# A change to a kernel

A Trainium2 kernel in raw Bass. Each change is traced through the code before it is run; then its result is given, and at the end why.

## The inputs

From the reference program:

~~~python
kernel_name = 'mk_flamingo_gated_d2_seqx_r4_6a0ac6'
~~~

The reference program's inputs, by name, type and shape:

~~~text
x: float32 [8, 512, 256]
ctx_1024: float32 [8, 512, 256]
mask_Bx1xS2_if1: int32 [8, 1, 512]
g_xattn: float32 [2]
g_ffn: float32 [2]
L0_xattn_wq: float32 [256, 256]
L0_xattn_bq: float32 [256]
L0_xattn_wk: float32 [256, 256]
L0_xattn_bk: float32 [256]
L0_xattn_wv: float32 [256, 256]
L0_xattn_bv: float32 [256]
L0_xattn_wo: float32 [256, 256]
L0_xattn_bo: float32 [256]
L0_ffn_wg: float32 [256, 8]
L0_ffn_fc1_w: float32 [8, 1024, 256]
L0_ffn_fc1_b: float32 [8, 1024]
L0_ffn_fc2_w: float32 [8, 1024, 256]
L0_ffn_fc2_b: float32 [8, 256]
L0_ffn_ln_gamma: float32 [256]
L0_ffn_ln_beta: float32 [256]
L1_xattn_q_map: float32 [256, 256]
L1_xattn_k_map: float32 [256, 256]
L1_xattn_v_map: float32 [256, 256]
L1_xattn_output_map: float32 [256, 256]
L1_ffn_weight: float32 [256, 256]
L1_ffn_bias: float32 [256]
~~~

## The kernel

This version passes the check below. Parts that the changes do not touch are left out, as marked.

~~~python
from contextlib import ExitStack
import concourse.bass as bass
from concourse import mybir
F32 = mybir.dt.float32
FP8 = mybir.dt.float8e4
BF16 = mybir.dt.bfloat16
F32R = mybir.dt.float32r
I32 = mybir.dt.int32
ACT = mybir.ActivationFunctionType
ALU = mybir.AluOpType
AX = mybir.AxisListType
ds = bass.ds
P = 128
B, SEQ, D = 8, 512, 256
TPB = SEQ // P
NT = B * TPB
N = B * SEQ
KD = D // P
# ... lines 19 to 27 left out
TILES = CHUNK // P
# ... lines 29 to 31 left out
HALF = P // 2
# ... lines 33 to 73 left out
def build(nc, a, out, stop=99):
    ctx = ExitStack()
    with ctx:
        S = Shared()
        S.nc, S.a, S.out, S.w = nc, a, out, {}
        S.sem = lambda name: ctx.enter_context(nc.semaphore(name))
        S.stage_sems, S.sems_ctx = [], ExitStack()
# ... lines 81 to 85 left out
        S.X = sb("X", [P, NT, D])
        S.BIG = sb("BIG", [P, NT, D])
        S.ident = sb("ident", [P, P])
        S.identb = sb("identb", [P, P], BF16)
        S.onesb = sb("onesb", [P, P], BF16)
        S.triu = sb("triu", [P, P], BF16)
        S.rank8 = sb("rank8", [P, E])
        S.half = sb("half", [P, TPB])
        S.tg = sb("tg", [P, 4])
        S.w0 = sb("w0", [P, 4, KD, D])
# ... lines 96 to 104 left out
        S.b1T = sb("b1T", [P, E * KF])
        S.idx = sb("idx", [P, 2, NT])
        S.gate = sb("gate", [P, 2, NT])
        S.logit = sb("logit", [P, NT, E])
        S.slot_get = sb("slot_get", [P, SLOTS], I32)
        S.slot_put = sb("slot_put", [P, SLOTS], I32)
        S.amax = sb("amax", [P, B - 1 + TPB])
        S.wscale, S.wrscale = sb("wscale", [P, 1]), sb("wrscale", [P, 1])
        S.wquant = sb("wquant", [P, KD, D], BF16)
        S.qs = [dram(f"qs{l}", (H, 2, DH, N)) for l in range(2)]
        S.ks = [dram(f"ks{l}", (H, 2, DH, N)) for l in range(2)]
        S.key_centre = [dram(f"key_centre{l}", (8, N)) for l in range(2)]
        S.query_centre = dram("query_centre", (8, SEQ))
        S.outs = [dram(f"outs{l}", (B * G, HG, 32, SEQ)) for l in range(2)]
        S.normed = dram("normed", (N, D))
        S.ytok = dram("ytok", (E * CAP + 2 * N, D))
# ... lines 121 to 138 left out
    S.stage_sems = []
def centre_rows(S):
    rows = S.BIG[0:B, 6 * TPB:8 * TPB, :].bitcast(F32R).rearrange("b (n t) d -> b n (t d)", n=4)
    return rows[:, 0:2, :], rows[:, 2, :], rows[:, 3, :]
def mask_buffer(S, b):
    first = 5 * TPB + (b % 2) * KD
    return S.BIG[:, first:first + KD, :].bitcast(I32).rearrange("p t d -> p (t d)")
def load_mask(S, e, b):
    e.dma_start(mask_buffer(S, b), S.a["mask_Bx1xS2_if1"][b, :, :].broadcast_to([P, SEQ])).then_inc(S.ld_m[b % 2], 16)
def context_buffer(S, b):
    return S.BIG[:, (b % 2) * TPB:(b % 2 + 1) * TPB, :]
def load_context(S, e, b, count):
    e.dma_start(context_buffer(S, b), S.a["ctx_1024"][ds(b, 1), :, :].rearrange("o (t p) c -> p (o t) c", p=P)).then_inc(count, 16)
def load_tokens(S, e, b0, b1, count):
    e.dma_start(S.X[:, b0 * TPB:b1 * TPB, :], S.a["x"][b0:b1, :, :].rearrange("b (t p) c -> p (b t) c", p=P)).then_inc(count, 16)
class Norm:
    def __init__(self, S, sb, sem, n="", sets=2):
        self.S, self.sets = S, sets
# ... lines 157 to 171 left out
    def power(self, e, b, j):
        if past((b + 1) * TPB):
            e.wait_ge(self.agg, (b + 1) * TPB)
        e.tensor_scalar(self.var[j][:, :], self.mv[j][:, :, 1], 1e-5, None, ALU.add).then_inc(self.vard, 1)
# ... lines 176 to 196 left out
    def activate(self, e, b, src, dst, on_gpsimd=True):
# ... lines 198 to 200 left out
        for t in range(TPB):
            e.activation(dst[:, t, :], src[:, t, :], ACT.Identity, bias=self.shift[j][:, t:t + 1],
                         scale=self.rstd[j][:, t:t + 1]).then_inc(self.normed, 1)
# ... lines 204 to 219 left out
        self.S, self.l, self.ctx = S, l, ExitStack()
# ... lines 221 to 254 left out
def max_products(e, banks, q, k, i):
    t, p = i // 2, i % 2
    for hh in range(2):
        at = slice(HALF * hh, HALF * (hh + 1))
        mm = e.matmul(banks[hh], q[at, p, t * P:(t + 1) * P], k[at, p, :], start=True, stop=True)
    return mm
def take_maxima(e, nmax, pair, i):
    t, p = i // 2, i % 2
    return e.tensor_reduce(nmax[:, :].rearrange("p (x y t) -> p x y t", x=2, y=2)[:, :, p, t], pair[:, :, :],
                           AX.X, ALU.max, negate=True)
def take_maxima_apart(e, nmax, banks, i):
    t, p = i // 2, i % 2
    for hh in range(2):
        last = e.tensor_reduce(nmax[:, :].rearrange("p (x y t) -> p x y t", x=2, y=2)[:, hh, p, t:t + 1], banks[hh],
                               AX.X, ALU.max, negate=True)
# ... lines 270 to 306 left out
def load_group(S, l, e, n, q, k, count, which):
    b, g = n // G, n % G
    at = slice(b * SEQ, (b + 1) * SEQ)
    lo, hi = CENTRE
    moves = [(k[lo:hi, :, :], S.key_centre[l][:, at].rearrange("s (o t) -> s o t", o=1).broadcast_to([hi - lo, 2, SEQ])),
             (q[lo:hi, :, :], S.query_centre[:, :].rearrange("s (o t) -> s o t", o=1).broadcast_to([hi - lo, 2, SEQ]))]
    for hh in range(2):
        r, heads = FIRST_ROW[hh], slice(g * HG + hh, (g + 1) * HG, 2)
        moves += [(k[r:r + 2 * DH, :, :], S.ks[l][heads, 0:2, :, at].rearrange("h s d t -> (s d) h t")),
                  (q[r + DH:r + 3 * DH, :, :], S.qs[l][heads, 0:2, :, at].rearrange("h s d t -> (s d) h t")),
                  (k[r + 2 * DH:r + 3 * DH, :, :], S.ks[l][heads, 0, :, at].rearrange("h d t -> d h t")),
                  (q[r:r + DH, :, :], S.qs[l][heads, 0, :, at].rearrange("h d t -> d h t"))]
# ... lines 319 to 329 left out
class Projection:
# ... lines 331 to 334 left out
    def cut_high(self, e, b, evictions):
# ... lines 336 to 338 left out
        e.activation(self.parts[b % self.depth][HI], self.full[:, :, :], ACT.Copy).then_inc(self.high, 1)
# ... lines 340 to 370 left out
def project(S):
    nc, a = S.nc, S.a
    S.values = values = Values(S, 0)
    S.inputs = inputs = Inputs(S, 0)
    ctx, sb, ps, sem = scope(S, "p")
    with ctx:
        cT = [sb(f"cT{p}", [P, KD, SEQ], F32R) for p in ("hi", "lo")]
        hn = S.BIG[:, 2 * TPB:3 * TPB, :]
        hT = [sb(f"hT{p}", [P, KD, SEQ], F32R) for p in ("hi", "lo")]
        mb = S.BIG[:, 4 * TPB:4 * TPB + KD, :].rearrange("p t d -> p (t d)")
# ... lines 381 to 389 left out
        full = S.BIG[:, 3 * TPB:4 * TPB, :].rearrange("p (k t) d -> p k (t d)", k=KD)
# ... lines 391 to 396 left out
        S.ld_c, S.ld_x = [sem(f"first_c{j}") for j in range(2)], [sem(f"ld_x{j}") for j in range(3)]
        S.ld_m, S.ld_small = [sem(f"ld_m{j}") for j in range(2)], sem("ld_small")
# ... lines 399 to 402 left out
        ld, st = sem("ld"), sem("st")
# ... lines 404 to 423 left out
        with nc.Block() as block:
            @block.sync
            def _(e):
# ... lines 427 to 446 left out
                for l, rows in ((0, mparts), (1, both(mzero))):
                    for r in (0, 6):
                        e.dma_start(S.key_centre[l][r:r + 2, :].rearrange("s (b t) -> b s t", b=B), rows.bitcast(F32)).then_inc(st, 16)
                    for r in (2, 4):
                        e.dma_start(S.key_centre[l][r:r + 2, :].rearrange("s (b t) -> b s t", b=B), both(mone).bitcast(F32)).then_inc(st, 16)
                for r, rows in ((0, mone), (2, mzero), (4, mzero), (6, mone)):
                    e.dma_start(S.query_centre[r:r + 2, :], rows[0:2, :].bitcast(F32)).then_inc(st, 16)
                for b in range(B):
                    if b == 2:
                        inputs.wait_first_stored(e)
                        e.wait_ge(st, 16 * 12)
# ... lines 458 to 572 left out
            def _(e):
                load_weight(e, 2, "L0_xattn_wv", ld_raw["v0"])
                load_weight(e, 0, "L0_xattn_wq", ld_raw["q0"])
                def high_weight(n, j):
                    e.wait_ge(tr, n + 1)
                    if j == "v0":
                        e.activation(w[j][HI], columns(pw[j]), ACT.Copy).then_inc(whi, 1)
                    else:
                        e.activation(dims_first(w[j][HI], True), dims_first(columns(pw[j]), False), ACT.Copy,
                                     scale=0.25 if j == "q0" else 1.0).then_inc(whi, 1)
                def high_context(b):
# ... lines 584 to 586 left out
                    e.activation(cT[HI][:, :, :], pC[:, :, :], ACT.Copy).then_inc(high_c, 1)
                def high_tokens(b):
# ... lines 589 to 591 left out
                    e.activation(hT[HI][:, :, :], pH[:, :, :], ACT.Copy).then_inc(high_h, 1)
                def normalise(b):
                    if b:
                        e.wait_ge(turned_h, b)
                    nb.activate(e, b, S.X[:, tiles(b), :], hn)
# ... lines 597 to 608 left out
                e.activation(bq4[:, :], S.w["bq"][:, :], ACT.Copy, scale=0.25).then_inc(one, 1)
                e.wait_ge(one, 1)
                normalise(0)
                for b in range(B):
# ... lines 613 to 617 left out
                    e.activation(values.of(b), by_head(as_tokens(v0_bank(b))), ACT.Copy).then_inc(v_taken, 1)
# ... lines 619 to 625 left out
                e.activation(S.w["wo0"], columns(pw["o0"]), ACT.Copy).then_inc(ev, 1)
                e.activation(S.b1T[:, :], pb, ACT.Copy).then_inc(ev, 1)
# ... lines 628 to 630 left out
            def _(e):
# ... lines 632 to 636 left out
                def stats(b):
# ... lines 638 to 641 left out
                    nb.stats(e, b, b % 2, S.X[:, tiles(b), :])
                def low_queries(b):
                    hi, lo = q0.parts[b % 2]
                    for t in range(KD):
                        e.wait_ge(q0.high, b * KD + t + 1)
                        e.scalar_tensor_tensor(out=lo[:, t, :], in0=q0_bank(b)[:, t, :], scalar=bq4[:, t:t + 1], in1=hi[:, t, :],
                                               op0=ALU.add, op1=ALU.subtract).then_inc(q0.low, 1)
# ... lines 649 to 671 left out
                e.tensor_scalar(mf[:, 0, :], mi, 0.0, -1.0, ALU.not_equal, ALU.add).then_inc(c.up(), 1)
# ... lines 673 to 686 left out
                for b in range(B):
# ... lines 688 to 694 left out
                    for t in range(KD):
                        e.scalar_tensor_tensor(out=k0.full[:, t, :], in0=k0_bank(b)[:, t, :], scalar=S.w["bk"][:, t:t + 1],
                                               in1=mb[:, :], op0=ALU.add, op1=ALU.mult).then_inc(k0.taken, 1)
# ... lines 698 to 717 left out
                e.tensor_tensor(S.w["bo_b"][:, :], S.w["bo_b"][:, :], pv, ALU.add).then_inc(widened, 1)
def out_rows(S, b, g):
    r, kd = (g % 2) * HALF, g // 2
    return S.BIG[r:r + HALF, b * TPB + kd * KD:b * TPB + (kd + 1) * KD, :].rearrange("p t d -> p (t d)")
def attended(S, b, k, t):
    return S.BIG[:, b * TPB + k * KD:b * TPB + (k + 1) * KD, :].rearrange("p t d -> p (t d)")[:, t * P:(t + 1) * P]
# ... lines 724 to 726 left out
class Division:
    ROWS = slice(0, EARLY_BATCHES * H), slice(EARLY_BATCHES * H, B * H)
    def __init__(self, S, l):
        self.S, self.ctx = S, ExitStack()
# ... lines 731 to 735 left out
        self.inverted, self.high, self.low, self.picked, self.spread, self.scaled = (
            S.sem(f"d{l}_{x}") for x in ("inverted", "high", "low", "picked", "spread", "scaled"))
# ... lines 738 to 744 left out
    def cut_high(self, e, part):
        e.wait_ge(self.inverted, part + 1)
        e.activation(self.parts[HI][self.ROWS[part], :], self.rec[self.ROWS[part], :], ACT.Copy).then_inc(self.high, 1)
# ... lines 748 to 754 left out
    def scale(self, e, src, b, k):
        rows = self.S.BIG[:, b * TPB + k * KD:b * TPB + (k + 1) * KD, :].rearrange("p t d -> p (t d)")
        e.wait_ge(self.spread, b * KD + k + 1)
        e.tensor_tensor(rows, rows, src[:, :], ALU.mult).then_inc(self.scaled, 1)
    def spread_rows(self, e, out, b, k):
# ... lines 760 to 764 left out
        rows = self.ROWS[EARLY] if b < EARLY_BATCHES else slice(0, P)
# ... lines 766 to 770 left out
def attention(S, l):
    nc = S.nc
    S.division = division = Division(S, l)
# ... lines 774 to 777 left out
    with ctx:
# ... lines 779 to 815 left out
        with nc.Block() as block:
# ... lines 817 to 851 left out
            def _(e):
# ... lines 853 to 871 left out
                for n in range(NG):
# ... lines 873 to 878 left out
                    if l == 0 and n % G == 1:
                        x = S.X[:, tiles(n // G), :]
                        e.tensor_tensor(x, x, over_tiles(S.w["bo_b"]), ALU.add).then_inc(added, 1)
# ... lines 882 to 885 left out
            def _(e):
# ... lines 887 to 891 left out
                def score_unit(n, i):
# ... lines 893 to 895 left out
                    for hh in range(2):
                        at = slice(HALF * hh, HALF * (hh + 1))
                        mm = e.matmul(score_bank(n * U + i, hh), k[j][at, p, t * P:(t + 1) * P], q[j][at, p, :],
                                      start=True, stop=True)
                    mm.then_inc(scored, 1)
                def values(n, t, half):
# ... lines 902 to 905 left out
                    at = slice(half * D, (half + 1) * D)
                    for h in range(HG):
                        mm = e.matmul(pout[32 * h:32 * h + VW, at], v[:, b * TPB + t, g * HG + h, :], pexp[t][:, h, at],
# ... lines 909 to 943 left out
            def _(e):
                def take_outputs(n):
# ... lines 946 to 948 left out
                    e.activation(osb[n % 2][:, :], pout[:, :], ACT.Copy).then_inc(taken, 1)
# ... lines 950 to 962 left out
            def _(e):
# ... lines 964 to 978 left out
                def quantise_weight():
# ... lines 980 to 997 left out
                    e.tensor_tensor(wa[:, :, :], wv[:, :, :], wm[:, :, :], ALU.add).then_inc(c.up(), 1)
# ... lines 999 to 1011 left out
                for b in range(SCALED_AHEAD):
                    for kd in range(KD):
                        division.scale(e, spread_bank(b, kd), b, kd)
def tiles(b):
    return ds(b * TPB, TPB)
# ... lines 1017 to 1033 left out
def route(S):
    nc, division = S.nc, S.division
    ctx, sb, ps, sem = scope(S, "r")
    with ctx:
# ... lines 1038 to 1041 left out
        pY = [ps(f"pY{j}", [P, TPB, D]) for j in range(2)]
# ... lines 1043 to 1047 left out
        yd, upd, trh, hte, hte_late, ld = (sem(x) for x in ("yd", "upd", "trh", "hte", "hte_late", "ld"))
        LAST_OUTPUT, ON_VECTOR = B - SCALED_AHEAD - 1, B - 2
        def turned(b):
            late = b - LAST_OUTPUT - 2
            return pH if late < 0 else pY[late % 2][:, :, :].rearrange("p t d -> p (t d)").rearrange("p (k q) -> p k q", k=KD)
# ... lines 1053 to 1057 left out
        with nc.Block() as block:
            @block.tensor
            def _(e):
                def spread(b, k):
                    e.wait_ge(division.scaled, b * KD + k)
                    division.spread_rows(e, pD, b, k)
                def output(b):
                    e.wait_ge(division.scaled, (b + 1) * KD)
                    if b >= 2:
                        e.wait_ge(upd, b - 1)
                    output_product(e, S, pY[b % 2], b, S.w["wo0"]).then_inc(yd, 1)
                def turn_normed(b):
# ... lines 1070 to 1075 left out
                    turn(e, S, turned(b), S.BIG[:, tiles(b), :]).then_inc(trh, 1)
                def logits(b):
# ... lines 1078 to 1081 left out
                    apply_weight(e, pL[:, tiles(b), :], hT[b % 2], S.w["wg"]).then_inc(ld, 1)
# ... lines 1083 to 1101 left out
            def _(e):
                def copy(out, src):
                    return e.activation(out, src, ACT.Copy)
                def normalise(b):
                    nb.activate(e, b, S.X[:, tiles(b), :], S.BIG[:, tiles(b), :])
# ... lines 1107 to 1115 left out
            def _(e):
# ... lines 1117 to 1120 left out
                for b in range(B):
                    nb.wait(e, b)
                    e.dma_start(S.normed[b * SEQ:(b + 1) * SEQ, :].rearrange("(t p) d -> p t d", p=P),
                                S.BIG[:, tiles(b), :]).then_inc(kept, 16)
# ... lines 1125 to 1132 left out
            def _(e):
                for i in range(B):
                    x = S.X[:, tiles(i), :]
                    e.wait_ge(yd, i + 1)
                    e.scalar_tensor_tensor(out=x, in0=pY[i % 2][:, :, :], scalar=S.tg[:, 0:1], in1=x,
                                           op0=ALU.mult, op1=ALU.add).then_inc(upd, 1)
                    if i and i + SCALED_AHEAD - 1 < B:
                        division.scale(e, pD, i + SCALED_AHEAD - 1, 1)
# ... lines 1141 to 1149 left out
                    if i + SCALED_AHEAD < B:
                        division.scale(e, pD, i + SCALED_AHEAD, 0)
# ... lines 1152 to 1154 left out
                e.tensor_reduce(lmax[:, :], pL[:, :, :], AX.X, ALU.max).then_inc(greatest, 1)
# ... lines 1156 to 1161 left out
def place(S):
# ... lines 1163 to 1166 left out
    S.fc = fc = ExpertWeights(S)
    S.gathered = [S.sem(f"e_gathered{j}") for j in range(2)]
    with ctx:
        onehot = sb("onehot", [P, 2, NT, E], BF16)
        loc = sb("loc", [P, 2, NT, E])
        sel, keep, at, t2, t3, c0, c1, place_of, key = (sb(x, [P, 2, NT]) for x in (
            "sel", "keep", "at", "t2", "t3", "c0", "c1", "place_of", "key"))
# ... lines 1174 to 1191 left out
        earlier, totals = sb("earlier", [P, NT], BF16), sb("totals", [P, 2 * E], BF16)
        before = sb("before", [P, 2, NT, E], BF16)
# ... lines 1194 to 1199 left out
        first_part = lambda w: (slice(None), w // 2, slice((w % 2) * 4 * P, ((w % 2) * 4 + 4) * P))
        quarter = lambda qq: (qq // 2, slice(qq % 2 * QT, (qq % 2 + 1) * QT))
        with nc.Block() as block:
# ... lines 1203 to 1231 left out
            def _(e):
                e.activation(ex[:, :, :], S.logit[:, :, :], ACT.Exp).then_inc(scalar_done, 1)
                e.wait_ge(ramps, 5)
                e.activation(tile_of[:, :, :], tile_ids[:, :].rearrange("p (t o) -> p t o", o=1).broadcast_to([P, NT, SLOTS]), ACT.Copy
                             ).then_inc(scalar_done, 1)
                for w in ("gamma_b", "beta_b"):
                    e.activation(S.w[w][:, :], S.w[w][:, :], ACT.Copy, scale=S.tg[:, 2:3])
                for w in range(fc.GROUPS):
                    e.wait_ge(fc.trw, w + 1)
                    e.activation(fc.w1T[0][HI][first_part(w)], first_turned[w][:, :, :], ACT.Copy).then_inc(fc.wte, 1)
                e.wait_ge(tabled, KEYED)
                for qq in range(QUARTERS):
# ... lines 1244 to 1246 left out
                    for src, wide, n in ((key, key_wide, SLOTS), (c0, c0_wide, P)):
                        v = src[:, kk, t]
                        e.activation(wide[qq % 2][:, :, :], v.rearrange("p (t o) -> p t o", o=1).broadcast_to(
                            [P, QT, n]), ACT.Copy).then_inc(scalar_done, 1)
                e.wait_ge(fc.ldw2, 16)
                for w in range(fc.GROUPS):
                    e.activation(fc.w2[0][:, 2 * w:2 * w + 2, HI, :], fc.raw[:, 2 * w:2 * w + 2, :], ACT.Copy).then_inc(fc.w2e, 1)
            @block.vector
            def _(e):
# ... lines 1256 to 1267 left out
                e.tensor_reduce(topr[:, 0, :], rank[:, :, :], AX.X, ALU.max).then_inc(c.up(), 1)
# ... lines 1269 to 1272 left out
                e.scalar_tensor_tensor(out=rest[:, :, :], in0=onehot[:, 0, :, :], scalar=-2.0, in1=ex[:, :, :],
                                       op0=ALU.mult, op1=ALU.add).then_inc(c.up(), 1)
                done()
                e.tensor_reduce(top[:, 1, :], rest[:, :, :], AX.X, ALU.max).then_inc(c.up(), 1)
# ... lines 1277 to 1281 left out
                e.tensor_reduce(topr[:, 1, :], rank[:, :, :], AX.X, ALU.max).then_inc(c.up(), 1)
# ... lines 1283 to 1291 left out
                e.tensor_reduce(top[:, 0, :], ex[:, :, :], AX.X, ALU.max).then_inc(c.up(), 1)
# ... lines 1293 to 1297 left out
                e.tensor_tensor(before[0:NT, 1, :, :], before[0:NT, 1, :, :], over_tile(totals[0:NT, 0:E]), ALU.add
                                ).then_inc(prefixed, 1)
                e.tensor_scalar(S.idx[:, :, :], topr[:, :, :], -1.0, float(E), ALU.mult, ALU.add).then_inc(c.up(), 1)
                e.tensor_reduce(lsum[:, :], ex[:, :, :], AX.X, ALU.add).then_inc(c.up(), 1)
# ... lines 1302 to 1304 left out
                e.tensor_reduce(sel[:, :, :], loc[:, :, :, :], AX.X, ALU.add).then_inc(c.up(), 1)
                done()
                e.tensor_scalar(t2[:, :, :], sel[:, :, :], 1.0 / P, -(P + 1) / (2.0 * P), ALU.mult, ALU.add).then_inc(c.up(), 1)
                e.tensor_scalar(at[:, :, :], sel[:, :, :], -1.0, None, ALU.add).then_inc(c.up(), 1)
                e.tensor_scalar(keep[:, :, :], sel[:, :, :], float(CAP + 1), None, ALU.is_lt).then_inc(c.up(), 1)
                done()
                e.tensor_scalar(t3[:, :, :], t2[:, :, :], 1.5 * 2.0 ** 23, None, ALU.add).then_inc(c.up(), 1)
                done()
                e.tensor_scalar(c1[:, :, :], t3[:, :, :], -1.5 * 2.0 ** 23, None, ALU.add).then_inc(c.up(), 1)
                done()
                e.scalar_tensor_tensor(out=place_of[:, :, :], in0=S.idx[:, :, :], scalar=float(CAP // P), in1=c1[:, :, :],
                                       op0=ALU.mult, op1=ALU.add).then_inc(c.up(), 1)
                e.scalar_tensor_tensor(out=c0[:, :, :], in0=c1[:, :, :], scalar=-float(P), in1=at[:, :, :],
                                       op0=ALU.mult, op1=ALU.add).then_inc(c.up(), 1)
                done()
                e.scalar_tensor_tensor(out=key[:, :, :], in0=place_of[:, :, :], scalar=1.0, in1=keep[:, :, :],
                                       op0=ALU.add, op1=ALU.mult).then_inc(tabled, 1)
# ... lines 1322 to 1326 left out
                e.tensor_tensor(gs[:, :], score[:, 0, :], score[:, 1, :], ALU.add).then_inc(c.up(), 1)
# ... lines 1328 to 1359 left out
                e.scalar_tensor_tensor(out=token[:, :], in0=held[:, :], scalar=float(P), in1=pS[:, 1, :],
                                       op0=ALU.mult, op1=ALU.add).then_inc(c.up(), 1)
# ... lines 1362 to 1366 left out
                e.tensor_tensor(lost[:, :], lost[:, :], second[:, :], ALU.add).then_inc(c.up(), 1)
                e.wait_ge(c.sem, c.k - 1)
                e.scalar_tensor_tensor(out=spare[:, :], in0=second[:, :], scalar=-(N - P) / P, in1=spare[:, :],
                                       op0=ALU.mult, op1=ALU.add).then_inc(c.up(), 1)
                e.wait_ge(c.sem, c.k - 1)
                e.scalar_tensor_tensor(out=S.slot_get[:, :], in0=token[:, :], scalar=-float(P), in1=lost[:, :],
                                       op0=ALU.add, op1=ALU.add).then_inc(c.up(), 1)
                e.wait_ge(c.sem, c.k - 1)
                e.scalar_tensor_tensor(out=S.slot_put[:, :], in0=token[:, :], scalar=float(E * CAP - P), in1=spare[:, :],
                                       op0=ALU.add, op1=ALU.add).then_inc(c.up(), 1)
# ... lines 1377 to 1394 left out
    S.sems_ctx = ExitStack()
# ... lines 1396 to 1403 left out
class ExpertWeights:
    GROUPS = 4
    def __init__(self, S):
        self.S, self.ctx = S, ExitStack()
# ... lines 1408 to 1445 left out
    def cut_fc2_low(self, e, n, x, w):
        m, at = n * self.GROUPS + w, slice(2 * w, 2 * w + 2)
        e.wait_ge(self.w2e, 2 * m + 1)
        e.tensor_tensor(self.w2[x][:, at, LO, :], self.raw[:, at, :], self.w2[x][:, at, HI, :], ALU.subtract).then_inc(self.w2e, 1)
    def cut_fc2(self, e, n, x, w):
# ... lines 1451 to 1453 left out
        at = slice(2 * w, 2 * w + 2)
        cut(e, self.w2[x][:, at, HI, :], self.w2[x][:, at, LO, :], self.raw[:, at, :], self.w2e,
# ... lines 1456 to 1463 left out
def experts(S):
    nc, a = S.nc, S.a
    ctx, sb, ps, sem = scope(S, "e")
    with ctx:
# ... lines 1468 to 1475 left out
        pY = [ps(f"pY{t}", [P, 2, D]) for t in range(TILES)]
        ldb = sem("ldb")
        S.first_context = sem("first_context")
# ... lines 1479 to 1482 left out
        S.yst = yst = sem("yst", keep=True)
# ... lines 1484 to 1491 left out
        turn_bank = lambda m, g: turned[:, :, :] if m or not g else pY[g][:, :, :].rearrange("p o d -> p (o d)").rearrange(
            "p (j q) -> p j q", q=P)
        with nc.Block() as block:
# ... lines 1495 to 1509 left out
            def _(e):
# ... lines 1511 to 1536 left out
                def output_tile(s, t):
                    f, x = s % KF, s // KF // NCH % 2
                    token = slice(t * P, (t + 1) * P)
                    e.matmul(pY[t][:, :, :], hid[s % 3][HI][:, token], w2[x][:, f, :, :], start=(f == 0), stop=False)
                    mm = e.matmul(pY[t][:, HI, :], hid[s % 3][LO][:, token], w2[x][:, f, HI, :],
# ... lines 1542 to 1578 left out
            def _(e):
                for s in range(STEPS):
# ... lines 1581 to 1595 left out
                    e.activation(hid[s % 3][HI][:, :], full[s % 2][:, :], ACT.Copy).then_inc(hi, 1)
            @block.vector
            def _(e):
# ... lines 1599 to 1604 left out
                def take_output(m):
                    def first(t):
                        e.wait_ge(down, m * TILES + t + 1)
                        e.tensor_tensor(y[:, t, :], pY[t][:, LO, :], b2[:, :], ALU.add).then_inc(summed, 1)
# ... lines 1609 to 1612 left out
                    for t in range(TILES):
# ... lines 1614 to 1616 left out
                        e.tensor_tensor(y[:, t, :], pY[t][:, HI, :], y[:, t, :], ALU.add).then_inc(ye, 1)
# ... lines 1618 to 1640 left out
            def _(e):
# ... lines 1642 to 1644 left out
                for m in range(CHUNKS):
                    if m < B:
                        x = S.X[:, tiles(m), :]
                        e.tensor_tensor(x, x, over_tiles(S.w["beta_b"]), ALU.add).then_inc(shifted, 1)
# ... lines 1649 to 1659 left out
        last = e.matmul(out[:, t, :], w[:, k, t * P:(t + 1) * P], src[:, k, :], start=(k == 0), stop=(k == KD - 1))
# ... lines 1661 to 1663 left out
        last = project_column(e, out, w, src, t)
    return last
def combine(S):
    nc = S.nc
    S.values = values = Values(S, 1)
    S.inputs = inputs = Inputs(S, 1)
    ctx, sb, ps, sem = scope(S, "c")
    with ctx:
        last = EARLY_GROUPS - 1
# ... lines 1673 to 1694 left out
        with nc.Block() as block:
# ... lines 1696 to 1729 left out
            def _(e):
# ... lines 1731 to 1737 left out
                for b in range(B):
                    x, acc = S.X[:, tiles(b), :], S.BIG[:, tiles(b), :]
                    for kk in range(2):
                        e.wait_ge(got[b % 2][kk], 16 * (b // 2 + 1))
                        for t in range(TPB):
                            e.scalar_tensor_tensor(out=acc[:, t, :], in0=yg[b % 2][:, kk, t, :],
                                                   scalar=S.gate[:, kk, ds(b * TPB + t, 1)], in1=acc[:, t, :],
                                                   op0=ALU.mult, op1=ALU.add).then_inc(added, 1)
# ... lines 1746 to 1753 left out
                    for t in range(TPB):
                        e.scalar_tensor_tensor(out=x[:, t, :], in0=acc[:, t, :], scalar=nb1.rstd[0][:, t:t + 1], in1=x[:, t, :],
                                               op0=ALU.mult, op1=ALU.add).then_inc(upd, 1)
# ... lines 1757 to 1826 left out
            def _(e):
                def take_context(b):
# ... lines 1829 to 1831 left out
                    e.activation(cT[b % 2][:, :, :], pC[:, :, :], ACT.Copy).then_inc(taken_c, 1)
                def take_keys(b):
# ... lines 1834 to 1836 left out
                    e.activation(k1.full[:, :, :], pK[:, :, :], ACT.Copy).then_inc(k1.taken, 1)
                    k1.cut_high(e, b, 1)
                def take_values(b):
                    e.wait_ge(v_done, b + 1)
                    e.activation(values.of(b), by_head(as_tokens(pK)), ACT.Copy).then_inc(v_taken, 1)
                def normalise(b):
# ... lines 1843 to 1845 left out
                    for t in range(TPB):
                        e.activation(hn[:, t, :], S.X[:, b * TPB + t, :], ACT.Identity, bias=shift[b % 2][:, t:t + 1],
                                     scale=nb2.rstd[b % 2][:, t:t + 1]).then_inc(nb2.normed, 1)
                def take_turned(b):
# ... lines 1850 to 1852 left out
                    e.activation(hT[:, :, :], pH[:, :, :], ACT.Copy).then_inc(hte, 1)
                def high_queries(b):
# ... lines 1855 to 1857 left out
                    e.activation(q1[b % 2][HI], pQ[:, :, :], ACT.Copy, scale=0.25).then_inc(q_high, 1)
# ... lines 1859 to 1904 left out
def add_bias(S, e, b):
    x = S.X[:, tiles(b), :]
    return e.tensor_tensor(x, x, over_tiles(S.w["fb_b"]), ALU.add)
def merge(S):
    nc, division = S.nc, S.division
    ctx, sb, ps, sem = scope(S, "m")
    with ctx:
        nb = Norm(S, sb, sem)
        nb.use_shift(sb, sem)
        pY = [ps(f"pY{j}", [P, TPB, D]) for j in range(2)]
        pD = [ps(f"pD{j}", [P, SEQ]) for j in range(KD)]
        pW = ps("pW", [P, KD, D], BF16)
        yd, upd, late, wtr, wte = (sem(x) for x in ("yd", "upd", "late", "wtr", "wte"))
        with nc.Block() as block:
            @block.tensor
            def _(e):
                def spread(b):
                    for k in range(KD):
                        if b > SCALED_AHEAD:
                            e.wait_ge(division.scaled, (b - 1) * KD + k + 1)
                        division.spread_rows(e, pD[k], b, k)
                def output(b):
                    e.wait_ge(division.scaled, (b + 1) * KD)
                    if b >= 2:
                        e.wait_ge(upd, b - 1)
                    output_product(e, S, pY[b % 2], b, S.w["wo1"]).then_inc(yd, 1)
# ... lines 1931 to 1933 left out
                        last = e.transpose(pW[:, k, t * P:(t + 1) * P], S.wquant[:, t, k * P:(k + 1) * P], S.identb[:, :])
                last.then_inc(wtr, 1)
                for b in range(B):
                    if b:
                        output(b)
                    if b + SCALED_AHEAD < B:
                        spread(b + SCALED_AHEAD)
            @block.scalar
            def _(e):
                e.wait_ge(wtr, 1)
                e.activation(quantised_weight(S), pW[:, :, :], ACT.Copy).then_inc(wte, 1)
                e.activation(S.w["fb_b"][:, :], S.w["fb_b"][:, :], ACT.Copy, scale=S.tg[:, 3:4])
                for b in range(B):
                    if b == B - 1:
                        e.wait_ge(late, 2)
                    nb.activate(e, b, S.X[:, tiles(b), :], S.BIG[:, tiles(b), :], b < B - 1)
                    if b == 0:
                        division.cut_high(e, LATE)
            @block.gpsimd
            def _(e):
                for b in range(B - 1):
                    nb.power_and_shift(e, b)
                    if b:
                        nb.wait(e, b - 1)
                        add_bias(S, e, b - 1)
                nb.wait(e, B - 3)
                e.wait_ge(late, 1)
                e.tensor_tensor(nb.rstd[(B - 1) % 2][:, :], nb.var[(B - 1) % 2][:, :], S.half[:, :], ALU.pow).then_inc(nb.powed, 1)
                nb.wait(e, B - 2)
                e.wait_ge(late, 2)
                add_bias(S, e, B - 2)
            @block.vector
            def _(e):
                def scale(b):
                    for k in range(KD):
                        division.scale(e, pD[k], b, k)
                def update(b):
                    x = S.X[:, tiles(b), :]
                    e.wait_ge(yd, b + 1)
                    e.scalar_tensor_tensor(out=x, in0=pY[b % 2][:, :, :], scalar=S.tg[:, 1:2], in1=x, op0=ALU.mult,
                                           op1=ALU.add).then_inc(upd, 1)
                    e.wait_ge(upd, b + 1)
                    if b >= 2:
                        nb.wait(e, b - 2)
                    nb.stats(e, b, b % 2, x)
                def greatest(b):
                    nb.wait(e, b)
                    e.tensor_reduce(S.amax[:, b:b + 1], S.BIG[:, tiles(b), :], AX.XY, ALU.max,
                                    apply_absolute_value=True)
                def last_variance():
                    j = (B - 1) % 2
                    e.wait_ge(nb.agg, B * TPB)
                    e.tensor_scalar(nb.var[j][:, :], nb.mv[j][:, :, 1], 1e-5, None, ALU.add).then_inc(late, 1)
                def last_shift():
                    j = (B - 1) % 2
                    e.wait_ge(nb.powed, B)
                    e.scalar_tensor_tensor(out=nb.shift[j][:, :], in0=nb.mv[j][:, :, 0], scalar=-1.0, in1=nb.rstd[j][:, :],
                                           op0=ALU.mult, op1=ALU.mult).then_inc(late, 1)
                def last_greatest():
                    for t in range(TPB):
                        n = (B - 1) * TPB + t
                        e.wait_ge(nb.normed, n + 1)
                        e.tensor_reduce(S.amax[:, B - 1 + t:B + t], S.BIG[:, n, :], AX.X, ALU.max,
                                        apply_absolute_value=True)
                for b in range(B):
                    update(b)
                    if b == 0:
                        division.invert(e, LATE)
                    if b == 1:
                        division.cut_low(e, LATE)
                    if b + SCALED_AHEAD < B:
                        scale(b + SCALED_AHEAD)
                    if b == B - 1:
                        last_variance()
                    if b:
                        greatest(b - 1)
                    if b == B - 1:
                        last_shift()
                last_greatest()
    S.division.ctx.close()
# ... lines 2014 to 2019 stand in the diff
    with ctx:
        am, scale, rscale, inv1, inv = (sb(x, [P, 1]) for x in ("am", "scale", "rscale", "inv1", "inv"))
        top, kept, rec, factor, ones = sb("top", [1, 1]), sb("kept", [1, 1]), sb("rec", [1, 1]), sb("factor", [1, 1]), sb("ones", [1, P])
        v = [sb(f"v{j}", [P, TPB, D]) for j in range(3)]
        near, halved, half_near = ([sb(f"{x}{j}", [P, TPB, D], FP8) for j in range(3)] for x in ("near", "halved", "half_near"))
        once, twice, minus_twice = (sb(x, [P, P], FP8) for x in ("once", "twice", "minus_twice"))
        vqT = [sb(f"vqT{j}", [P, KD, SEQ], BF16) for j in range(2)]
        o = [sb(f"o{j}", [P, TPB, D]) for j in range(2)]
        wqT = quantised_weight(S)
        pV = [ps(f"pV{j}", [P, KD, SEQ]) for j in range(2)]
        pY = [ps(f"pY{j}", [P, TPB, D]) for j in range(2)]
        pA, pB = pY[0][0:1, 0, 0:P], pY[1][:, 0, 0:1]
        turned, factored, oned = sem("turned"), sem("factored"), sem("oned")
        MOST, FACTOR, SCALE, INVERSE = 1, 5, 6, 9
        scaled, cut_near, cut_half, half_done, signed = (sem(x) for x in ("scaled", "cut_near", "cut_half", "half_done", "signed"))
        trv, vte, yd, fin = (sem(x) for x in ("trv", "vte", "yd", "fin"))
        st = [sem(f"st{j}") for j in range(2)]
        with nc.Block() as block:
# ... lines 2038 to 2048 stand in the diff
                for b in range(BIASED_EARLY, B):
# ... lines 2050 to 2105 stand in the diff
                e.wait_ge(factored, FACTOR)
                e.matmul(pB, ones[:, :], factor[:, :], start=True, stop=True).then_inc(turned, 1)
                e.wait_ge(signed, 3)
                turn_rounded(0)
                e.wait_ge(factored, SCALE)
                output(0)
                turn_rounded(1)
                for b in range(1, B):
                    if b + 1 < B:
                        turn_rounded(b + 1)
                    output(b)
# ... lines 2117 to 2138 stand in the diff
                e.tensor_reduce(top[:, :], pA, AX.X, ALU.max).then_inc(c.up(), 1)
                e.wait_ge(c.sem, c.k)
                e.tensor_scalar(kept[:, :], top[:, :], 1e-12, None, ALU.max).then_inc(c.up(), 1)
                e.wait_ge(c.sem, c.k)
                e.reciprocal(rec[:, :], kept[:, :]).then_inc(c.up(), 1)
                e.wait_ge(c.sem, c.k)
                e.tensor_scalar(factor[:, :], rec[:, :], FP8_MAX, None, ALU.mult).then_inc(c.up(), 1)
                e.wait_ge(turned, 2)
                e.tensor_copy(scale[:, :], pB).then_inc(c.up(), 1)
                e.wait_ge(c.sem, c.k)
                e.reciprocal(rscale[:, :], scale[:, :]).then_inc(c.up(), 1)
                e.wait_ge(c.sem, c.k)
                e.tensor_tensor(inv1[:, :], rscale[:, :], S.wrscale[:, :], ALU.mult).then_inc(c.up(), 1)
                e.wait_ge(c.sem, c.k)
                e.tensor_tensor(inv[:, :], inv1[:, :], S.tg[:, 3:4], ALU.mult).then_inc(c.up(), 1)
                near_part(0)
                half_near_part(0)
                near_part(1)
                half_near_part(1)
                e.wait_ge(factored, INVERSE)
                for b in range(2, B + 2):
                    if b < B:
                        near_part(b)
                        half_near_part(b)
                    if b - 2 >= BIASED_EARLY:
                        e.wait_ge(oned, b - BIASED_EARLY)
                    output(b - 2)
_INS = ['x', 'ctx_1024', 'mask_Bx1xS2_if1', 'g_xattn', 'g_ffn', 'L0_xattn_wq', 'L0_xattn_bq', 'L0_xattn_wk',
        'L0_xattn_bk', 'L0_xattn_wv', 'L0_xattn_bv', 'L0_xattn_wo', 'L0_xattn_bo', 'L0_ffn_wg', 'L0_ffn_fc1_w',
        'L0_ffn_fc1_b', 'L0_ffn_fc2_w', 'L0_ffn_fc2_b', 'L0_ffn_ln_gamma', 'L0_ffn_ln_beta', 'L1_xattn_q_map',
        'L1_xattn_k_map', 'L1_xattn_v_map', 'L1_xattn_output_map', 'L1_ffn_weight', 'L1_ffn_bias']
def kernel(**inputs):
    import numpy as _np
    import concourse.bacc as _bacc
    from concourse import mybir as _mybir
    from concourse.bass_utils import run_bass_kernel_spmd as _run
    nc = _bacc.Bacc("TRN2", target_bir_lowering=False, num_devices=1)
    arrays, args = {}, {}
    for name in _INS:
        v = _np.ascontiguousarray(inputs[name])
        arrays[f"in_{name}"] = v
        args[name] = nc.dram_tensor(f"in_{name}", v.shape, _mybir.dt.from_np(v.dtype), kind="ExternalInput").ap()
    out = nc.dram_tensor("out_x", (B, SEQ, D), _mybir.dt.float32, kind="ExternalOutput").ap()
    build(nc, args, out)
    r = _run(nc, [arrays], core_ids=[0])
    return r.results[0]["out_x"]
~~~

## The check

Each version is built for the chip and then run in the instruction-level simulator with its race detector on. The run must end, and the outputs must be finite and agree with the reference within bounds. A version can fail by a data race, a semaphore race, a deadlock, NaN or inf, wrong values, a read of memory that it has not written, or a refusal by the build. The simulator fills memory that was never written with NaN and refuses most reads of bytes that still belong to an earlier tile.

## Change 1, to the kernel above

~~~diff
--- before.py
+++ after.py
@@ -2014,6 +2014,19 @@
     S.inputs.ctx.close()
     S.values.ctx.close()
 EIGHTH = 128.0
+def pieces(b):
+    return 2 if b in (0, B - 1) else 1
+def upto(b, n=None):
+    return sum(pieces(x) for x in range(b)) + (pieces(b) if n is None else n)
+def piece_tiles(b, n):
+    width = TPB // pieces(b)
+    return range(n * width, (n + 1) * width)
+def piece(v, b, n):
+    t = piece_tiles(b, n)
+    return v[:, t[0]:t[-1] + 1, :]
+def turned_piece(v, b, n):
+    t = piece_tiles(b, n)
+    return v[:, :, t[0] * P:(t[-1] + 1) * P]
 def quantise(S):
     nc = S.nc
     ctx, sb, ps, sem = scope(S, "q")
@@ -2038,11 +2051,12 @@
             @block.sync
             def _(e):
                 for b in range(B):
-                    e.wait_ge(fin, b + 1)
-                    e.dma_start(S.out[b:b + 1, :, :].rearrange("o (t p) d -> p (o t) d", p=P),
-                                o[b % 2][:, :, :]).then_inc(st[b % 2], 16)
+                    for n in range(pieces(b)):
+                        e.wait_ge(fin, upto(b, n + 1))
+                        e.dma_start(piece(S.out[b:b + 1, :, :].rearrange("o (t p) d -> p (o t) d", p=P), b, n),
+                                    piece(o[b % 2], b, n)).then_inc(st[b % 2], 16)
                 for j in range(2):
-                    e.wait_ge(st[j], 16 * (B // 2))
+                    e.wait_ge(st[j], 16 * (B // 2 + 1))
             @block.gpsimd
             def _(e):
                 e.memset(ones[:, :], 1.0).then_inc(oned, 1)
@@ -2050,56 +2064,64 @@
                     add_bias(S, e, b).then_inc(oned, 1)
             @block.scalar
             def _(e):
-                def scale_rows(b):
+                def scale_rows(b, n):
                     if b >= 3:
-                        e.wait_ge(cut_near, b - 2)
-                    e.activation(v[b % 3][:, :, :], S.BIG[:, tiles(b), :], ACT.Copy, scale=scale[:, 0:1]).then_inc(scaled, 1)
-                def halve(b):
-                    e.wait_ge(scaled, b + 1)
+                        e.wait_ge(cut_near, upto(b - 3))
+                    e.activation(piece(v[b % 3], b, n), piece(S.BIG[:, tiles(b), :], b, n), ACT.Copy, scale=scale[:, 0:1]
+                                 ).then_inc(scaled, 1)
+                def halve(b, n):
+                    e.wait_ge(scaled, upto(b, n + 1))
                     if b >= 3:
-                        e.wait_ge(trv, b - 2)
-                    e.activation(halved[b % 3][:, :, :], v[b % 3][:, :, :], ACT.Copy, scale=0.5, saturate=False).then_inc(half_done, 1)
+                        e.wait_ge(trv, upto(b - 3))
+                    e.activation(piece(halved[b % 3], b, n), piece(v[b % 3], b, n), ACT.Copy, scale=0.5, saturate=False
+                                 ).then_inc(half_done, 1)
                 def take_turned(b):
-                    e.wait_ge(trv, b + 1)
-                    if b >= 2:
-                        e.wait_ge(yd, b - 1)
-                    e.activation(vqT[b % 2][:, :, :], pV[b % 2][:, :, :], ACT.Copy).then_inc(vte, 1)
+                    for n in range(pieces(b)):
+                        e.wait_ge(trv, upto(b, n + 1))
+                        if b >= 2:
+                            e.wait_ge(yd, upto(b - 2))
+                        e.activation(turned_piece(vqT[b % 2], b, n), turned_piece(pV[b % 2], b, n), ACT.Copy).then_inc(vte, 1)
                 for out, times in ((once, 1.0), (twice, 2.0), (minus_twice, -2.0)):
                     e.activation(out[:, :], S.identb[:, :], ACT.Copy, scale=times, saturate=False).then_inc(signed, 1)
                 e.wait_ge(factored, SCALE)
                 for b in range(2):
-                    scale_rows(b)
-                    halve(b)
+                    for n in range(pieces(b)):
+                        scale_rows(b, n)
+                        halve(b, n)
                 for b in range(B):
                     if b + 2 < B:
-                        scale_rows(b + 2)
+                        for n in range(pieces(b + 2)):
+                            scale_rows(b + 2, n)
                     take_turned(b)
                     if b + 2 < B:
-                        halve(b + 2)
+                        for n in range(pieces(b + 2)):
+                            halve(b + 2, n)
             @block.tensor
             def _(e):
                 def turn_rounded(b):
                     j = b % 3
-                    e.wait_ge(cut_near, b + 1)
-                    e.wait_ge(cut_half, b + 1)
-                    if b >= 2:
-                        e.wait_ge(vte, b - 1)
-                    for k in range(KD):
-                        for t in range(TPB):
-                            out, at = pV[b % 2][:, k, t * P:(t + 1) * P], slice(k * P, (k + 1) * P)
-                            e.matmul(out, near[j][:, t, at], once[:, :], start=True, stop=False)
-                            e.matmul(out, halved[j][:, t, at], twice[:, :], start=False, stop=False)
-                            last = e.matmul(out, half_near[j][:, t, at], minus_twice[:, :], start=False, stop=True)
-                    last.then_inc(trv, 1)
+                    for n in range(pieces(b)):
+                        e.wait_ge(cut_near, upto(b, n + 1))
+                        e.wait_ge(cut_half, upto(b, n + 1))
+                        if b >= 2:
+                            e.wait_ge(vte, upto(b - 2))
+                        for k in range(KD):
+                            for t in piece_tiles(b, n):
+                                out, at = pV[b % 2][:, k, t * P:(t + 1) * P], slice(k * P, (k + 1) * P)
+                                e.matmul(out, near[j][:, t, at], once[:, :], start=True, stop=False)
+                                e.matmul(out, halved[j][:, t, at], twice[:, :], start=False, stop=False)
+                                last = e.matmul(out, half_near[j][:, t, at], minus_twice[:, :], start=False, stop=True)
+                        last.then_inc(trv, 1)
                 def output(b):
-                    e.wait_ge(vte, b + 1)
-                    if b >= 2:
-                        e.wait_ge(fin, b - 1)
-                    for t in range(TPB):
-                        for k in range(KD):
-                            last = e.matmul(pY[b % 2][:, t, :], vqT[b % 2][:, k, t * P:(t + 1) * P], wqT[:, k, :], start=(k == 0),
-                                            stop=(k == KD - 1))
-                    last.then_inc(yd, 1)
+                    for n in range(pieces(b)):
+                        e.wait_ge(vte, upto(b, n + 1))
+                        if b >= 2:
+                            e.wait_ge(fin, upto(b - 2))
+                        for t in piece_tiles(b, n):
+                            for k in range(KD):
+                                last = e.matmul(pY[b % 2][:, t, :], vqT[b % 2][:, k, t * P:(t + 1) * P], wqT[:, k, :], start=(k == 0),
+                                                stop=(k == KD - 1))
+                        last.then_inc(yd, 1)
                 e.wait_ge(factored, MOST)
                 e.transpose(pA, am[:, :], S.ident[:, :]).then_inc(turned, 1)
                 e.wait_ge(oned, 1)
@@ -2117,22 +2139,26 @@
             @block.vector
             def _(e):
                 def near_part(b):
-                    e.wait_ge(scaled, b + 1)
-                    if b >= 3:
-                        e.wait_ge(trv, b - 2)
-                    e.tensor_scalar(near[b % 3][:, :, :], v[b % 3][:, :, :], EIGHTH, -EIGHTH, ALU.min, ALU.max, saturate=False).then_inc(cut_near, 1)
+                    for n in range(pieces(b)):
+                        e.wait_ge(scaled, upto(b, n + 1))
+                        if b >= 3:
+                            e.wait_ge(trv, upto(b - 3))
+                        e.tensor_scalar(piece(near[b % 3], b, n), piece(v[b % 3], b, n), EIGHTH, -EIGHTH, ALU.min, ALU.max,
+                                        saturate=False).then_inc(cut_near, 1)
                 def half_near_part(b):
-                    e.wait_ge(half_done, b + 1)
-                    if b >= 3:
-                        e.wait_ge(trv, b - 2)
-                    e.tensor_scalar(half_near[b % 3][:, :, :], halved[b % 3][:, :, :], EIGHTH / 2, -EIGHTH / 2, ALU.min, ALU.max, saturate=False
-                                    ).then_inc(cut_half, 1)
+                    for n in range(pieces(b)):
+                        e.wait_ge(half_done, upto(b, n + 1))
+                        if b >= 3:
+                            e.wait_ge(trv, upto(b - 3))
+                        e.tensor_scalar(piece(half_near[b % 3], b, n), piece(halved[b % 3], b, n), EIGHTH / 2, -EIGHTH / 2,
+                                        ALU.min, ALU.max, saturate=False).then_inc(cut_half, 1)
                 def output(b):
-                    e.wait_ge(yd, b + 1)
-                    if b >= 2:
-                        e.wait_ge(st[b % 2], 16 * (b // 2))
-                    e.scalar_tensor_tensor(out=o[b % 2][:, :, :], in0=pY[b % 2][:, :, :], scalar=inv[:, 0:1], in1=S.X[:, tiles(b), :],
-                                           op0=ALU.mult, op1=ALU.add).then_inc(fin, 1)
+                    for n in range(pieces(b)):
+                        e.wait_ge(yd, upto(b, n + 1))
+                        if b >= 2:
+                            e.wait_ge(st[b % 2], 16 * (b // 2 + (b % 2 == 0)))
+                        e.scalar_tensor_tensor(out=piece(o[b % 2], b, n), in0=piece(pY[b % 2], b, n), scalar=inv[:, 0:1],
+                                               in1=piece(S.X[:, tiles(b), :], b, n), op0=ALU.mult, op1=ALU.add).then_inc(fin, 1)
                 c = Chain(factored)
                 e.tensor_reduce(am[:, :], S.amax[:, :], AX.X, ALU.max).then_inc(c.up(), 1)
                 e.wait_ge(turned, 1)
~~~

### Trace

1. The hunks, in order, all in `quantise` or just before it.
- New helpers: `pieces(b)` is 2 for b = 0 and 7, else 1; `upto` gives cumulative piece counts; `piece` slices token tiles, `turned_piece` slices columns.
- Sync: one store per piece, waits on `fin`, counts on `st[b % 2]`, final wait raised to 80.
- Scalar: `scale_rows`, `halve`, `take_turned` per piece; touches `v`, `halved`, `vqT`, `pV`, and `cut_near`, `scaled`, `trv`, `yd`, `vte`, `half_done`.
- Tensor: `turn_rounded` and `output` per piece; writes `pV`, `pY`; `trv`, `yd` rise per piece.
- Vector: `near_part`, `half_near_part`, `output` per piece; reads `pY`, writes `o`; new `st` wait.

2. Counts. `upto(b)` without `n` includes batch b: upto(0..7) = 2, 3, 4, 5, 6, 7, 8, 10. Also upto(0,1) = 1, upto(0,2) = 2, upto(1,1) = 3, upto(7,1) = 9, upto(7,2) = 10. The old wait `b - 2` on a three-deep buffer meant batch b−3 done, which `upto(b - 3)` restates: b = 3 waits for 2, b = 7 for upto(4) = 6. The old `b - 1` meant batch b−2 done, now `upto(b - 2)`: b = 2 waits for 2, b = 7 for 7. Every reuse wait is translated faithfully.

3. Shapes. For b = 0, width = 2; piece 0 is tiles 0–1, piece 1 tiles 2–3. `turned_piece` gives columns 0:256 and 256:512 on both k. For middle batches, tiles 0–3 and columns 0:512, the whole buffer. Source and destination use the same slice in each instruction, so every tile is written once before it is read. No allocation is added.

4. The `st` semaphores. `st[0]` gets batch 0 (two stores), 2, 4, 6: 80. `st[1]` gets 1, 3, 5, 7 (two stores): 80. The final wait `16 * (B // 2 + 1)` = 80 matches both. Vector waits: b = 2 needs 32 (both stores of batch 0), b = 4 needs 48, b = 6 needs 64; b = 3 needs 16, b = 5 needs 32, b = 7 needs 48. Can a wait be met by a mix of stores? The Trainium skill, DMA: Bandwidth & Descriptors, warns that two transfers in flight on one semaphore can fill each other's count. No wait names 16 on `st[0]` or 64 on `st[1]`, the values inside a pair. A later store on the same semaphore follows `fin` of the very output that waited. For b = 7, piece 1 repeats the wait for 48 after piece 0, when the value may be rising past 48; vector already passed that value. Each wait falls on a boundary of whole stores.

5. Deadlock? Scalar opens with scale(0,0), halve(0,0), scale(0,1), halve(0,1), each `halve` waiting on `scaled` from its own earlier instruction. Vector runs near (0,0), (0,1), then half_near (0,0), (0,1). Tensor `turn_rounded(0)` needs `cut_near` and `cut_half` at 1, then 2. Scalar `take_turned(0)` needs `trv` 1, then 2, all supplied upstream. At the end, scalar at b = 5 scales batch 7 after `cut_near` ≥ 6 (batch 4), takes batch 5, halves 7 after `trv` ≥ 6. Each wait refers to the same batch as before, and no cycle appears.

6. PSUM layout of `pV`. `ps(f"pV{j}", [P, KD, SEQ])` is 2 × 512 elements. The dtype default of `ps` is left out, but these are plain matmul outputs, and the Trainium skill, PSUM — Partial Sum Buffer, states that trn2 matmuls write fp32, that a bank holds 512 fp32, and that two engines on one bank and quadrant at once collide even at disjoint columns. So k = 0 is one bank and k = 1 another; the four tensors of 4 KiB fill all eight banks. A token piece is half of each bank: piece 0 is columns 0:256 of both banks, piece 1 columns 256:512 of the same two banks.

7. Who is in those banks for batch 0? Tensor finishes piece 0 and does `last.then_inc(trv, 1)`, so `trv` = 1. Scalar in `take_turned(0)`, n = 0, waits `e.wait_ge(trv, upto(b, n + 1))` = 1 and reads `turned_piece(pV[0], 0, 0)`, columns 0:256 of both banks on 128 partitions. Tensor, n = 1, waits only `cut_near` ≥ 2 and `cut_half` ≥ 2; the `vte` wait stands under `if b >= 2`. It then issues twelve matmuls into `pV[0][:, k, 256:512]`, 128 partitions each. Does anything order the scalar read against those writes? `cut_near` and `cut_half` come from vector, which depends on `scaled` and `half_done`, raised before `take_turned(0)`. The scalar read needs `trv` = 1 only, and tensor first waits on `vte` in `output(0)`, after both pieces. Scalar's intervening `scale_rows(2, 0)` has no wait, since b < 3. Neither side waits on the other: a ScalarE read and TensorE writes share a bank and all four quadrants, unordered. In the passing code the read waited for the whole batch, so this pairing is new.

8. The same for batch 7. Tensor piece 1 waits `vte` ≥ upto(5) = 7, not 9; scalar reads piece 0 of `pV[1]` after `trv` ≥ 9. The conflict repeats there.

9. `pY`. `[P, TPB, D]` puts tiles 0–1 in the first 2 KiB and tiles 2–3 in the second. A piece is exactly one bank, so vector reading piece 0 after `yd` ≥ 1 and tensor writing piece 1 are in different banks. `pA` and `pB` alias bank 0 of `pY[0]` and `pY[1]`; `e.wait_ge(factored, SCALE)` still precedes `output(0)`. That split is sound.

10. Accumulation bits. Each output block in `pV` runs its three matmuls, start to stop, before the next block's `start=True`, so no two groups are open together. Clearing bits leaves data intact, so piece 0's columns survive piece 1's starts. In `pY` the two k matmuls of a tile are adjacent.

11. SBUF neighbours. On scalar, halve(0,0) reads `v[0]` tiles 0–1 after `scaled` ≥ 1, and scale(0,1) writes tiles 2–3. In `vqT`, tensor `output` piece 0 reads columns 0:256 after `vte` ≥ 1 while scalar writes 256:512; these bytes are disjoint and in SBUF. `halve` overwrites `halved[b % 3]` after `trv` ≥ upto(b−3), which implies `cut_half` for that batch. Stores read `o` pieces after `fin` at the matching count.

12. Weighing. Counts, shapes and waits all agree, and no deadlock or semaphore ambiguity is found. One fault stands: `pV` is split along columns within banks, so the ScalarE read of piece 0 and the TensorE writes of piece 1 have no semaphore between them, first at batch 0 and again at batch 7. The missing order holds on every schedule; only whether the detector reports it without actual overlap in time is uncertain. The forecast is a data race in the form of a PSUM bank conflict on `pV[0]`.

Verdict before the run: it fails with a data race (chance of passing: 17 in 100).

### Result

The version failed with a data race.

~~~text
PsumBankConflict: PSUM bank conflict (core 0): Activation READ(q_pV0) and the earlier PE WRITE(q_pV0) both use PSUM bank 0, partitions 0-31, and nothing orders them: the earlier instruction is PE instruction #8413 and engine Activation is only synchronized with PE instructions through #8407.
Prior Instruction I-22008 :  PE Matmult out=[dt.float32@q_pV0_set+384:[[1024, 128], [1, 128]]] in=[dt.float8e4@q_minus_twice_set:[[128, 128], [1, 128]], dt.float8e4@q_half_near0_set+768:[[1024, 128], [1, 128]]] start_tensor_calc=False stop_tensor_calc=True tile_size=(128, 128) tile_position=(0, 0) 
Current Instruction I-21921 : ACT Activation wait:S[q_trv]>=1 out=[dt.bfloat16@q_vqT0_set:[[1024, 128], [512, 2], [1, 256]]] in=[dt.float32@q_pV0_set:[[1024, 128], [512, 2], [1, 256]], 0, 1, 0] func=ActivationFunctionType.Copy  update:S[q_vte]++1
~~~

## Trying a fix

Step 7 found it: the Activation READ waits only `q_trv` >= 1, while the PE WRITE at `q_pV0_set+384` is tile 3, piece 1, k = 0, bank 0. Step 8's batch 7 case has the same slip. Each read needs the batch's last `trv`, so one line mends both.

~~~diff
--- before.py
+++ after.py
@@ -2078,5 +2078,5 @@
                 def take_turned(b):
                     for n in range(pieces(b)):
-                        e.wait_ge(trv, upto(b, n + 1))
+                        e.wait_ge(trv, upto(b))
                         if b >= 2:
                             e.wait_ge(yd, upto(b - 2))
~~~

Batch 0 now reads `pV[0]` after `trv` 2, batch 7 reads `pV[1]` after 10; the next writes to either buffer still wait on `vte`. The split evictions, products and stores remain. A deadlock is the new risk, but all scaling and halving for the batch precedes `take_turned`, and `turn_rounded` needs no `vte` of its own batch. The `pY` pieces fill separate banks, and the `st` counts hold, so a hidden second fault is unlikely. Chance of passing: 92 in 100.

The patched version passed the check.

The run confirms that the pair is ordered in the simulator; the patched version was not run on a chip. The patch cures the fault: both copies of a split batch now wait for its last `trv`. It gives up the overlap of piece 0's eviction with piece 1's `turn_rounded` matmuls, and keeps the split copies, products and stores. Laying out `pV` with one bank per piece could keep that overlap; no run tested it.

## Why change 1 failed

The rule is in the message and in the Trainium skill, PSUM — Partial Sum Buffer: two engines on one bank and quadrant collide even at disjoint columns. A chip would be harmed whenever the two overlap: that page reports status 1004 and mostly wrong data for the reader.

Before the change one `trv` increment followed all of a batch's matmuls, and the read waited for it.

The trace in hindsight. Steps 6 and 7 decided it, and they hold. Step 6 inferred fp32 for `pV` with the default of `ps` left out; the message prints `dt.float32@q_pV0_set`. Step 12's doubt about whether the detector needs overlap is settled: the message gives as its ground that nothing orders the pair. Step 8's repeat at batch 7 was never reported on its own; the same patched line covers it. The patched version keeps the `st` waits and the `pY` split, consistent with steps 4 and 9 in the simulator only.

To carry over. When a matmul stage and its PSUM eviction are split into pieces to overlap them, give the pieces different 2 KiB banks or different quadrants. If two pieces share a bank and quadrant, the read of one must be ordered by a semaphore against the writes of the other, even at disjoint columns.
